# A change to a kernel

A Trainium2 kernel in raw Bass. Each change is traced through the code before it is run; then its result is given, and at the end why.

## The inputs

The reference program's inputs, by name, type and shape:

~~~text
x: float32 [8, 512, 256]
ctx_1024: float32 [8, 512, 256]
mask_BxS2_bf1: bool [8, 512]
L0_attn_W_q: float32 [256, 256]
L0_attn_W_k: float32 [256, 256]
L0_attn_W_v: float32 [256, 256]
L0_attn_W_g: float32 [256, 256]
L0_attn_W_o: float32 [256, 256]
L0_attn_log_decay: float32 [256]
L0_xattn_Wq: float32 [256, 1024]
L0_xattn_bq: float32 [1024]
L0_xattn_Wk: float32 [256, 1024]
L0_xattn_bk: float32 [1024]
L0_xattn_Wv: float32 [256, 1024]
L0_xattn_bv: float32 [1024]
L0_xattn_Wo: float32 [1024, 256]
L0_xattn_bo: float32 [256]
L0_ffn_fast_b: float32 [16, 16]
L0_ffn_w_fc: float32 [1024, 256]
L0_ffn_w_proj: float32 [256, 1024]
L0_ffn_u: float32 [1024, 16]
L0_ffn_v: float32 [16, 256]
L0_ffn_gate: float32 []
~~~

## The kernel

This version passes the check below. Parts that the changes do not touch are left out, as marked.

~~~python
from contextlib import ExitStack
import concourse.bass as bass
from concourse import mybir
ACT = mybir.ActivationFunctionType
ALU = mybir.AluOpType
AX = mybir.AxisListType
F32 = mybir.dt.float32
F32R = mybir.dt.float32r
BF16 = mybir.dt.bfloat16
U8 = mybir.dt.uint8
P = 128
B, T, D = 8, 512, 256
DK = D // P
NT = T // P
CHUNK = 32
HEADS, DH = 16, 64
HD = HEADS * DH
PAIRS = HEADS // 2
# ... lines 19 to 23 left out
LOWEST = -3e38
# ... lines 25 to 38 left out
def batch_cols(dram, b):
    v = dram.rearrange("(k p) (b t) -> b p k t", p=P, t=T)
    if isinstance(b, int):
        return v[b]
    return v[bass.ds(b, 1)].rearrange("b p k t -> (b p) k t")
def row_of(dram, b):
    return dram[b:b + 1, :] if isinstance(b, int) else dram[bass.ds(b, 1), :]
def decoder_layer(nc, a, out):
    x1_dram = nc.dram_tensor("x1_scratch", [D, B * T], F32, kind="Internal").ap()
    y2_dram = nc.dram_tensor("y2_scratch", [D, B * T], F32, kind="Internal").ap()
    with ExitStack() as whole:
# ... lines 50 to 60 left out
        ps = whole.enter_context(nc.psum_tensor("ps", [P, 8, T], F32))
        with ExitStack() as attention:
# ... lines 63 to 66 left out
            c["wo"] = sb(attention, "wo", [P, PAIRS, D], F32)
            c["bq"] = sb(attention, "bq", [P, PAIRS], F32)
            c["bk"] = sb(attention, "bk", [P, PAIRS], F32)
            c["bo"] = sb(attention, "bo", [P, DK], F32)
            c["bv"] = sb(attention, "bv", [P, 2, PAIRS], F32)
# ... lines 72 to 77 left out
def linear_attention_phase(nc, ctx, sb, a, c, ps, x1_dram):
# ... lines 79 to 96 left out
    v = sb(ctx, "v_tok", [P, NT, D], F32)
    s = sb(ctx, "s_masked", [P, NT, P], F32)
# ... lines 99 to 136 left out
    QO, G, VY, S, ST = ps[:, 0:2, :], ps[:, 2:4, :], ps[:, 4:6, :], ps[:, 6, :], ps[:, 7, :]
    with nc.Block() as block:
# ... lines 139 to 183 left out
        def _(pool):
# ... lines 185 to 194 left out
            for k in range(DK):
# ... lines 196 to 202 left out
                pool.tensor_tensor(c["wfc"][:, k], c["wfc"][:, k], wfc[:, k], ALU.add).then_inc(f_step, 1)
# ... lines 204 to 207 left out
        def _(act):
# ... lines 209 to 211 left out
            def front(b):
                act.wait_ge(g_ps, b + 1)
                if not (isinstance(b, int) and b == 0):
                    act.wait_ge(gate_used, b)
                act.activation(gate[:], G, ACT.Sigmoid).then_inc(g_out, 1)
                for m in range(DK):
                    act.wait_ge(qm_ps, 2 * b + m + 1)
                    if m == 0 and not (isinstance(b, int) and b == 0):
                        act.wait_ge(s_ps, b)
                    act.activation(qm[:, m], QO[:, m], ACT.Copy).then_inc(qm_out, 1)
            def square(b):
                act.wait_ge(dev_out, b + 1)
                if not (isinstance(b, int) and b == 0):
# ... lines 225 to 253 left out
        def _(dve):
# ... lines 255 to 257 left out
            def split_x(b, par):
                dve.wait_ge(x_in[par], 8 * (b - par) + 16)
                if not (isinstance(b, int) and b < 2):
# ... lines 261 to 283 left out
            for j in range(5):
                dve.tensor_scalar(nbit[:], bits[:, j, :], -1.0, 1.0, ALU.mult, ALU.add).then_inc(pow_step, 1)
                n += 1
                dve.wait_ge(pow_step, n)
                dve.scalar_tensor_tensor(out=factor[:], in0=bits[:, j, :], scalar=decay[:, j:j + 1],
                                         in1=nbit[:], op0=ALU.mult, op1=ALU.add).then_inc(pow_step, 1)
# ... lines 290 to 297 left out
            def finish_y(b, par):
                for m in range(DK):
                    dve.wait_ge(y_ps, 2 * b + m + 1)
                    if m == 0 and not (isinstance(b, int) and b == 0):
                        dve.wait_ge(dev_out, b)
                    dve.scalar_tensor_tensor(out=y[:, m], in0=x[:, par, m], scalar=2.0, in1=VY[:, m],
                                             op0=ALU.mult, op1=ALU.add).then_inc(y_out, 1)
                dve.wait_ge(y_out, 2 * b + 2)
                if not (isinstance(b, int) and b == 0):
                    dve.wait_ge(var_ps, b)
                dve.tensor_tensor(tile_sum[:], y[:, 0], y[:, 1], ALU.add).then_inc(y_sum_out, 1)
            def sum_squares(b):
                dve.wait_ge(sq_out, b + 1)
                dve.wait_ge(mean_ps, b + 1)
                dve.tensor_tensor(tile_sum[:], sq[:, 0], sq[:, 1], ALU.add).then_inc(sq_sum_out, 1)
            def subtract_mean(b):
                dve.wait_ge(mean_ps, b + 1)
                dve.wait_ge(y_out, 2 * b + 2)
                if not (isinstance(b, int) and b == 0):
# ... lines 317 to 319 left out
            def mask_scores(b):
                dve.wait_ge(s_ps, b + 1)
                if not (isinstance(b, int) and b == 0):
                    dve.wait_ge(o_ps, 2 * b)
                dve.tensor_tensor(s[:], S.rearrange("p (t n) -> p t n", n=P),
                                  dmask[:].rearrange("p (o n) -> p o n", o=1).to_broadcast([P, NT, P]),
                                  ALU.mult).then_inc(s_out, 1)
            def normalise(b):
# ... lines 328 to 330 left out
                if not (isinstance(b, int) and b == 0):
# ... lines 332 to 334 left out
            def gated(b):
                dve.wait_ge(o_ps, 2 * b + 2)
                dve.wait_ge(g_out, b + 1)
                if not (isinstance(b, int) and b == 0):
                    dve.wait_ge(y_ps, 2 * b)
                if not (isinstance(b, int) and b == 0):
# ... lines 341 to 358 left out
            def step(b, par, last):
# ... lines 360 to 366 left out
                if isinstance(b, int) and b == 1:
# ... lines 368 to 372 left out
            dve.tensor_tensor(scale[:], wabs[:, 0], wabs[:, 1], ALU.add).then_inc(f_sum, 1)
            gated(0)
            dve.wait_ge(f_abs, 2)
            dve.tensor_reduce(psc[:], wabs[:].rearrange("p k (j n) -> p n (k j)", n=D), AX.X, ALU.add).then_inc(f_sum, 1)
# ... lines 377 to 401 left out
        def _(pe):
# ... lines 403 to 411 left out
            def queries(b, par):
                if not (isinstance(b, int) and b == 0):
# ... lines 414 to 421 left out
            def gates(b, par):
                pe.wait_ge(x_split, 2 * b + 2)
                if not (isinstance(b, int) and b == 0):
# ... lines 425 to 428 left out
            def mean(b):
                pe.wait_ge(y_sum_out, b + 1)
                if not (isinstance(b, int) and b == 0):
# ... lines 432 to 436 left out
            def values(b, par, tiles):
                if not (isinstance(b, int) and b == 0):
                    pe.wait_ge(y_out, 2 * b)
                vb = VY.rearrange("p a (t n) -> p (a t) n", n=D)
                for t in tiles:
# ... lines 442 to 444 left out
            def scores(b, par):
                pe.wait_ge(qm_out, 2 * b + 2)
                if not (isinstance(b, int) and b == 0):
                    pe.wait_ge(s_out, b)
                for t in range(NT):
# ... lines 450 to 452 left out
            def attend(b):
                pe.wait_ge(s_out, b + 1)
                pe.wait_ge(v_out, 2 * b + 2)
                for m in range(DK):
                    for t in range(NT):
# ... lines 458 to 466 left out
            values(0, 0, range(NT))
            attend(0)
            def step(b, par):
# ... lines 470 to 475 left out
                values(b, par, range(1, NT))
# ... lines 477 to 507 left out
def cross_attention_phase(nc, ctx, sb, a, c, ps, x1_dram, y2_dram):
# ... lines 509 to 515 left out
    mask = sb(ctx, "mask", [P, T], F32)
    q1, q2, k1, k2 = (sb(ctx, n, [P, 2, 2, T], F32R) for n in ("q1", "q2", "k1", "k2"))
    v = sb(ctx, "v_b", [P, NT, HD], F32)
    prob = sb(ctx, "prob", [P, 2, NT * T], F32)
# ... lines 520 to 524 left out
    att = sb(ctx, "att", [P, PAIRS, T], F32)
    y2 = sb(ctx, "y2", [P, DK, T], F32)
    out_bias = sb(ctx, "out_bias", [P, DK], F32)
    junk = sb(ctx, "junk", [P, NT, T], BF16)
    mx = sb(ctx, "mx", [P, 2, 2, NT], F32)
    nm_hi, nm_lo = (sb(ctx, "nm_" + n, [P, 2, 2, NT], BF16) for n in ("hi", "lo"))
# ... lines 531 to 533 left out
    q_ps, q_hi_out, q_lo_out = sem("q_ps"), sem("q_hi_out"), sem("q_lo_out")
    k_ps, k_hi_out, k_lo_out, k_mask = sem("k_ps"), sem("k_hi_out"), sem("k_lo_out"), sem("k_mask")
    smax_ps, smax_out, nm_out = sem("smax_ps"), sem("smax_out"), sem("nm_out")
    row_ps, row_out = sem("row_ps"), sem("row_out")
    st_ps, exp_out, pv_ps, acc_out = sem("st_ps"), sem("exp_out"), sem("pv_ps"), sem("acc_out")
# ... lines 539 to 543 left out
    W0, W1, W2 = ps[:, 5, :], ps[:, 6, :], ps[:, 7, :]
    OWN = (slice(0, DH), slice(DH, P))
    OTHER = (OWN[1], OWN[0])
    MAX_ROW, MASK_ROW = (DH, 0), (DH + 32, 32)
    def per_pair(b, p):
        return b * PAIRS + p
    with nc.Block() as block:
        @block.sync
        def _(sp):
            def load(b):
                if not (isinstance(b, int) and b == 0):
                    sp.dma_start(raw_x, batch_cols(x1_dram, b)).then_inc(x_in, 16)
                    sp.dma_start(raw_c, batch_cols(a["cT"], b)).then_inc(ctx_in, 16)
                sp.dma_start(mask_u8[:], row_of(a["mask"], b).partition_broadcast(P)).then_inc(mask_in, 16)
# ... lines 558 to 580 left out
        def _(pool):
            def add_key_tiles(g, h, first):
                n = 4 * g + 2 * h
                pool.wait_ge(exp_out, n + 2)
                pool.tensor_tensor(half[:], prob[:, h, 0:2 * T], prob[:, h, 2 * T:4 * T],
                                   ALU.add).then_inc(acc_out, 1)
# ... lines 587 to 589 left out
                pool.tensor_tensor(acc[:, h, :], half[:, 0:T], half[:, T:2 * T], ALU.add).then_inc(acc_out, 1)
# ... lines 591 to 596 left out
            def batch(b, first, last):
                for p in range(PAIRS):
                    for h in range(2):
                        add_key_tiles(per_pair(b, p), h, first and p == 0)
                    if p == PAIRS - 3 and not last:
# ... lines 602 to 613 left out
        def _(act):
            act.preload_act_table_set("natural_log_exp_and_others")
            def exps(g, h, s, first):
                act.wait_ge(st_ps, 4 * g + 2 * h + s + 1)
                if not first and s == 0:
                    act.wait_ge(pv_ps, g)
                    act.wait_ge(acc_out, 4 * g - 2 + 2 * h)
                act.activation(prob[:, h, s * 2 * T:(s + 1) * 2 * T], ps[:, 2 * s:2 * s + 2, :], ACT.Exp,
                               scale=SCALE).then_inc(exp_out, 1)
# ... lines 623 to 629 left out
            def queries_hi(g, p):
                par = p % 2
                act.wait_ge(q_ps, g + 1)
                for h in range(2):
                    act.activation(q1[OWN[h], par, h, :], W0[OWN[h], :], ACT.Identity,
                                   bias=c["bq"][OWN[h], p:p + 1]).then_inc(q_hi_out, 1)
            def queries_twice(g, p):
                par = p % 2
                act.wait_ge(q_hi_out, 4 * g + 2)
                for h in range(2):
                    act.activation(q1[OTHER[h], par, h, :], f32(q1[OWN[h], par, h, :]), ACT.Copy).then_inc(q_hi_out, 1)
            def keys_hi(g, p):
                par = p % 2
                act.wait_ge(k_ps, g + 1)
                for h in range(2):
                    act.activation(k1[OWN[h], par, h, :], W1[OWN[h], :], ACT.Identity,
                                   bias=c["bk"][OWN[h], p:p + 1]).then_inc(k_hi_out, 1)
            def keys_twice(g, p):
                par = p % 2
                act.wait_ge(k_hi_out, 4 * g + 2)
                for h in range(2):
                    act.activation(k2[OWN[h], par, h, :], f32(k1[OWN[h], par, h, :]), ACT.Copy).then_inc(k_hi_out, 1)
            def values_out(b, first):
                if not first:
                    act.wait_ge(pv_ps, PAIRS * b)
                for i in range(2 * NT):
                    kt, n = divmod(i, 2)
                    act.wait_ge(v_ps, 8 * b + i + 1)
                    act.activation(v[:, kt, n * T:(n + 1) * T], (W0, W1)[i % 2], ACT.Copy).then_inc(v_out, 1)
            def round_inputs(b, first):
                if not first:
                    act.wait_ge(x_in, 16 * b)
                    act.wait_ge(k_ps, PAIRS * b)
                act.activation(x_hi[:], raw_x, ACT.Copy).then_inc(x_rounded, 1)
                if not first:
                    act.wait_ge(ctx_in, 16 * b)
                act.activation(c_hi[:], raw_c, ACT.Copy).then_inc(x_rounded, 1)
            def mask_rows(b, par):
                act.wait_ge(mask_done, b + 1)
                for h in range(2):
                    r = slice(MASK_ROW[h], MASK_ROW[h] + 1)
                    act.activation(k2[r, par, h, :], mask[r, :], ACT.Copy).then_inc(k_mask, 1)
            def max_row(g, p, h):
                r = slice(MAX_ROW[h], MAX_ROW[h] + 1)
                act.wait_ge(row_ps, 2 * g + h + 1)
                act.activation(q2[r, p % 2, h, :], W2[r, :], ACT.Copy).then_inc(row_out, 1)
            def project_pair(g, p):
                queries_hi(g, p)
                keys_hi(g, p)
                queries_twice(g, p)
                keys_twice(g, p)
            def batch(b, first, last):
                for p in range(PAIRS):
                    g = per_pair(b, p)
                    head = first and p == 0
                    nxt = not (last and p == PAIRS - 1)
                    nxt2 = not (last and p >= PAIRS - 2)
                    exps(g, 0, 0, head)
                    max_row(g, p, 1)
                    exps(g, 0, 1, head)
                    exps(g, 1, 0, head)
                    if not head:
                        reciprocal_estimate(g - 1, first and p == 1)
                    exps(g, 1, 1, head)
                    if p == 0:
                        values_out(b, first)
                        mask_rows(b, 1)
                    if nxt2:
                        project_pair(g + 2, (p + 2) % PAIRS)
                    if nxt:
                        max_row(g + 1, (p + 1) % PAIRS, 0)
                    if p == PAIRS - 3 and not last:
                        round_inputs(b + 1, False)
                    if p == PAIRS - 1 and not last:
                        mask_rows(b + 1, 0)
            round_inputs(0, True)
            act.wait_ge(consts, 6)
            project_pair(0, 0)
            project_pair(1, 1)
            mask_rows(0, 0)
            max_row(0, 0, 0)
            batch(0, True, False)
            with act.Fori(1, B - 1) as b:
                batch(b, False, False)
            batch(B - 1, False, True)
            reciprocal_estimate(PAIRS * B - 1, False)
        @block.vector
        def _(dve):
            scores_number = dve.alloc_register("scores_number")
            def first_split():
                dve.wait_ge(x_rounded, 1)
                dve.tensor_tensor(x_lo[:], raw_x, f32(x_hi[:]), ALU.subtract).then_inc(x_split, 1)
                dve.wait_ge(x_rounded, 2)
                dve.tensor_tensor(c_lo[:], raw_c, f32(c_hi[:]), ALU.subtract).then_inc(x_split, 1)
            def prepare_mask(b, first):
                dve.wait_ge(mask_in, 16 * b + 16)
                if not first:
                    dve.wait_ge(k_mask, 4 * b)
                dve.tensor_scalar(mask[:], mask_u8[:], 1.0, -MASKED, ALU.subtract, ALU.mult).then_inc(mask_done, 1)
                dve.wait_ge(mask_done, b + 1)
            def queries_lo(g, p):
                par = p % 2
                for h in range(2):
                    dve.wait_ge(q_hi_out, 4 * g + 2)
                    dve.scalar_tensor_tensor(out=q2[OWN[h], par, h, :], in0=W0[OWN[h], :],
                                             scalar=c["bq"][OWN[h], p:p + 1], in1=f32(q1[OWN[h], par, h, :]),
                                             op0=ALU.add, op1=ALU.subtract).then_inc(q_lo_out, 1)
            def keys_lo(g, p):
                par = p % 2
                for h in range(2):
                    dve.wait_ge(k_hi_out, 4 * g + 2)
# ... lines 741 to 758 stand in the diff
                                         in1=nm_hi[:, par, h, :], op0=ALU.mult,
                                         op1=ALU.subtract).then_inc(nm_out, 1)
            def normalise(b, g, p, first):
                dve.wait_ge(recip0_out, g + 1)
                dve.tensor_tensor(log_den[:], W2, recip0[:], ALU.mult).then_inc(newton, 1)
                dve.wait_ge(newton, 2 * g + 1)
                dve.scalar_tensor_tensor(out=recip[:], in0=log_den[:], scalar=2.0, in1=recip0[:],
                                         op0=ALU.subtract, op1=ALU.mult).then_inc(newton, 1)
                dve.wait_ge(newton, 2 * g + 2)
                dve.wait_ge(pv_ps, g + 1)
                if p == 0 and not first:
                    dve.wait_ge(o_ps, 2 * b)
                dve.scalar_tensor_tensor(out=att[:, p, :], in0=PV, scalar=-1.0, in1=recip[:], op0=ALU.mult,
                                         op1=ALU.mult).then_inc(att_out, 1)
            def projected_out(b, first):
                if first:
                    dve.wait_ge(bias_out, 1)
                dve.wait_ge(res_in, 16 * b + 16)
                if not first:
                    dve.wait_ge(stored, 16 * b)
                for m in range(DK):
                    dve.wait_ge(o_ps, 2 * b + m + 1)
                    dve.scalar_tensor_tensor(out=y2[:, m], in0=(W0, W1)[m], scalar=out_bias[:, m:m + 1],
                                             in1=x_res[:, m], op0=ALU.add, op1=ALU.add).then_inc(o_out, 1)
            def batch(b, first, last):
                for p in range(PAIRS):
                    g = per_pair(b, p)
                    nxt = not (last and p == PAIRS - 1)
                    nxt2 = not (last and p >= PAIRS - 2)
                    pn, bn = (p + 1, b) if p < PAIRS - 1 else (0, b + 1)
# ... lines 789 to 796 stand in the diff
                        normalise(b - 1, g - 1, PAIRS - 1, False)
                        projected_out(b - 1, isinstance(b, int) and b == 1)
                    if nxt2:
# ... lines 800 to 806 stand in the diff
            dve.wait_ge(consts, 6)
            dve.wait_ge(bias_ps, 1)
            dve.tensor_tensor(out_bias[:], ps[:, 0:DK, 0:1].rearrange("p m o -> p (m o)"), c["bo"][:],
                              ALU.add).then_inc(bias_out, 1)
# ... lines 811 to 819 stand in the diff
            with dve.Fori(2, B - 1) as b:
                batch(b, False, False)
            batch(B - 1, False, True)
            normalise(B - 1, PAIRS * B - 1, PAIRS - 1, False)
            projected_out(B - 1, False)
        @block.tensor
        def _(pe):
            def heads(bank, w, r_hi, r_lo, p):
                cols = slice(p * P, (p + 1) * P)
                return split_matmul(pe, bank, [(c[w + "_hi"][:, k, cols], c[w + "_lo"][:, k, cols],
                                                r_hi[:, k], r_lo[:, k]) for k in range(DK)])
            def queries(b, g, p):
                if p == 0:
                    pe.wait_ge(x_split, 2 * b + 2)
                heads(W0, "wq", x_hi, x_lo, p).then_inc(q_ps, 1)
            def keys(g, p):
# ... lines 836 to 843 stand in the diff
                pe.wait_ge(q_hi_out, 4 * g + 4)
                pe.wait_ge(k_lo_out, 2 * g + 2)
            def max_to_row(g, p, h):
                par, r = p % 2, slice(MAX_ROW[h], MAX_ROW[h] + 1)
                pe.wait_ge(nm_out, 4 * g + 2 * h + 2)
                for t in range(NT):
                    o = W2[r, t * P:(t + 1) * P]
                    pe.matmul(o, nm_hi[:, par, h, t:t + 1], c["ident"][:], start=True, stop=False)
                    mm = pe.matmul(o, nm_lo[:, par, h, t:t + 1], c["ident"][:], start=False, stop=True)
                mm.then_inc(row_ps, 1)
            def tile_scores(p, h, kt):
                par = p % 2
                cols = slice(kt * P, (kt + 1) * P)
                pe.matmul(ps[:, kt, :], k1[:, par, h, cols], q1[:, par, h, :], start=True, stop=False)
                return pe.matmul(ps[:, kt, :], k2[:, par, h, cols], q2[:, par, h, :], start=False, stop=True)
            def banks_free(g, h, s, first):
                if not (first and h == 0):
                    pe.wait_ge(exp_out, 4 * g + 2 * h + s - 1)
            def scores(g, p, h, s, first):
                banks_free(g, h, s, first)
                tile_scores(p, h, 2 * s)
                tile_scores(p, h, 2 * s + 1).then_inc(st_ps, 1)
            def weighted_values(p, kt):
                for h in range(2):
                    cols = slice((2 * p + h) * DH, (2 * p + h + 1) * DH)
                    mm = pe.matmul(PV[OWN[h], :], v[:, kt, cols], prob[:, h, kt * T:(kt + 1) * T],
                                   start=(kt == 0), stop=(kt == NT - 1))
                return mm
            def sums(g):
                pe.wait_ge(acc_out, 4 * g + 4)
                for h in range(2):
                    mm = pe.matmul(W2[OWN[h], :], c["ones_w"][:, 0:DH], acc[:, h, :], start=True, stop=True)
                mm.then_inc(den_ps, 1)
            def values(b):
# ... lines 878 to 884 stand in the diff
                        (c_hi[:, k, kt * P:(kt + 1) * P], c_lo[:, k, kt * P:(kt + 1) * P],
                         c["wv_hi"][:, k, n * T:(n + 1) * T], c["wv_lo"][:, k, n * T:(n + 1) * T])
                        for k in range(DK)]).then_inc(v_ps, 1)
            def project(b, tail):
                pe.wait_ge(att_out, PAIRS * b + PAIRS)
                for m in range(DK):
                    if not tail:
                        pe.wait_ge(v_out, 8 * b + 15 + m)
                    full_matmul(pe, (W0, W1)[m], [(c["wo"][:, p, m * P:(m + 1) * P], att[:, p, :])
                                                  for p in range(PAIRS)]).then_inc(o_ps, 1)
            def batch(b, first, last):
                for p in range(PAIRS):
                    g = per_pair(b, p)
                    nxt = not (last and p == PAIRS - 1)
                    nxt2 = not (last and p >= PAIRS - 2)
                    pn = (p + 1) % PAIRS
                    head = first and p == 0
                    pe.wait_ge(row_out, 2 * g + 1)
                    pe.wait_ge(k_hi_out, 4 * g + 4)
                    pe.wait_ge(q_lo_out, 2 * g + 2)
                    if p < 2:
                        pe.wait_ge(k_mask, 4 * b + 2 * p + 2)
# ... lines 907 to 930 stand in the diff
                        if not first:
                            project(b - 1, False)
                    if nxt2:
                        if p == 0:
                            pe.wait_ge(v_out, 8 * b + 8)
# ... lines 936 to 945 stand in the diff
                    pe.wait_ge(exp_out, 4 * g + 3)
# ... lines 947 to 976 stand in the diff
            mm.then_inc(bias_ps, 1)
            for g in range(2):
                if g:
                    pe.wait_ge(q_lo_out, 2)
                    pe.wait_ge(k_lo_out, 2)
                queries(0, g, g)
                keys(g, g)
            pe.wait_ge(bias_out, 1)
# ... lines 985 to 995 stand in the diff
                batch(b, False, False)
            batch(B - 1, False, True)
            sums(PAIRS * B - 1)
            project(B - 1, True)
def ffn_phase(nc, ctx, sb, a, c, ps, y2_dram, out):
    def sem(name):
        return ctx.enter_context(nc.semaphore("c_" + name))
    w_hi = sb(ctx, "wfc_hi", [P, DK, HID], F32R)
    w_lo = sb(ctx, "wfc_lo", [P, DK, HID], F32R)
    tern = sb(ctx, "tern_r", [P, HK, D], F32R)
    pscale = c["pscale"]
    def sems(*names):
        return [sem(n) for n in names]
    y2 = c["y2"]
    dev2, sq2 = (sb(ctx, n, [P, DK, T], F32) for n in ("dev2", "sq2"))
    est2, inv2, rs2 = (sb(ctx, n + "2", [P, T], F32) for n in ("est", "inv", "rs"))
    y2_sum, sq2_sum, y3_sum, sq3_sum = (sb(ctx, n, [P, T], F32) for n in ("y2_sum", "sq2_sum", "y3_sum", "sq3_sum"))
    x2 = sb(ctx, "x2", [P, 2, DK, T], F32)
    x_hi, x_lo = (sb(ctx, "cx_" + n, [P, 2, DK, T], F32R) for n in ("hi", "lo"))
    RH = 4
    r = sb(ctx, "relu", [P, RH, T], F32)
    rr = sb(ctx, "relu2", [P, RH, T], F32)
    h_hi, h_lo = (sb(ctx, "h_" + n, [P, HK, T], F32R) for n in ("hi", "lo"))
    y3 = sb(ctx, "y3", [P, DK, T], F32)
    dev3, sq3, x3 = (sb(ctx, n, [P, DK, T], F32) for n in ("dev3", "sq3", "x3"))
    est3, inv3, rs3 = (sb(ctx, n + "3", [P, T], F32) for n in ("est", "inv", "rs"))
    y_in, stored, w_round, w_split, tern_out = sems("y_in", "stored", "w_round", "w_split", "tern_out")
    mean2_ps, dev2_out, sq2_out, var2_ps, est2_out, rs2_out, x2_out = sems(
        "mean2_ps", "dev2_out", "sq2_out", "var2_ps", "est2_out", "rs2_out", "x2_out")
    mean3_ps, dev3_out, sq3_out, var3_ps, est3_out, rs3_out, x3_out = sems(
        "mean3_ps", "dev3_out", "sq3_out", "var3_ps", "est3_out", "rs3_out", "x3_out")
    y2_sum_out, sq2_sum_out, y3_sum_out, sq3_sum_out = sems(
        "y2_sum_out", "sq2_sum_out", "y3_sum_out", "sq3_sum_out")
    x_split, h_ps, relu_out, hi_out, rr_out, lo_out, p_ps, y3_out = sems(
        "x_split", "h_ps", "relu_out", "hi_out", "rr_out", "lo_out", "p_ps", "y3_out")
    HIDDEN = [ps[:, i, :] for i in (0, 1, 2, 7)]
    STAT3, STAT2 = ps[:, 3, :], ps[:, 4, :]
    OUT = ps[:, 5:7, :]
    def both(tile):
        return tile[:].rearrange("p (o t) -> p o t", o=1).to_broadcast([P, DK, T])
    with nc.Block() as block:
        @block.sync
        def _(sp):
            def load(b):
                sp.dma_start(y2[:], batch_cols(y2_dram, b)).then_inc(y_in, 16)
            def store(b):
                sp.wait_ge(x3_out, b + 1)
                sp.dma_start(batch_cols(out, b), x3[:]).then_inc(stored, 16)
            sp.wait_ge(dev2_out, 1)
            load(1)
            sp.wait_ge(dev2_out, 2)
            load(2)
            with sp.Fori(3, B) as b:
                sp.wait_ge(dev2_out, b)
                load(b)
                store(b - 3)
            for b in (B - 3, B - 2, B - 1):
                store(b)
            sp.wait_ge(stored, 16 * B)
        @block.gpsimd
        def _(pool):
            pool.tensor_copy(tern[:], c["tern"][:]).then_inc(tern_out, 1)
            def batch(b, first):
                for i in range(HK):
                    pool.wait_ge(relu_out, HK * b + i + 1)
                    if not (first and i < RH):
                        pool.wait_ge(lo_out, HK * b + i - RH + 1)
                    n = i % RH
                    pool.tensor_tensor(rr[:, n, :], r[:, n, :], r[:, n, :], ALU.mult).then_inc(rr_out, 1)
            batch(0, True)
            with pool.Fori(1, B) as b:
                batch(b, False)
        @block.scalar
        def _(act):
            def norm_square(dev, sq, dev_out, sq_out, sum_out, b, first):
                act.wait_ge(dev_out, b + 1)
                if not first:
                    act.wait_ge(sum_out, b)
                act.activation(sq[:], dev[:], ACT.Square).then_inc(sq_out, 1)
            def norm_root(stat, norm, sems, b, first):
# ... lines 1076 to 1124 left out
        def _(dve):
            def add_tiles(total, tiles, total_out, read, b, first):
                if not first:
                    dve.wait_ge(read, b)
                dve.tensor_tensor(total[:], tiles[:, 0], tiles[:, 1], ALU.add).then_inc(total_out, 1)
# ... lines 1130 to 1149 left out
            def inverse_root(norm, est_out, rs_out, b):
                stat, est, inv, rs = norm
                dve.wait_ge(est_out, 3 * b + 3)
                dve.scalar_tensor_tensor(out=rs[:], in0=stat, scalar=c["eps"][:, 0:1], in1=inv[:], op0=ALU.add,
                                         op1=ALU.mult).then_inc(rs_out, 1)
                dve.wait_ge(rs_out, 2 * b + 1)
                dve.scalar_tensor_tensor(out=rs[:], in0=rs[:], scalar=-3.0, in1=est[:], op0=ALU.add,
                                         op1=ALU.mult).then_inc(rs_out, 1)
                dve.wait_ge(rs_out, 2 * b + 2)
            def normalise2(b, par, first):
                inverse_root((STAT2, est2, inv2, rs2), est2_out, rs2_out, b)
                if not (isinstance(b, int) and b < 2):
# ... lines 1162 to 1165 left out
                if not (isinstance(b, int) and b < 2):
# ... lines 1167 to 1175 left out
            def residual(b, par, first):
                for m in range(DK):
# ... lines 1178 to 1180 left out
                    dve.scalar_tensor_tensor(out=y3[:, m], in0=OUT[:, m], scalar=pscale[:, m:m + 1],
                                             in1=x2[:, par, m], op0=ALU.mult, op1=ALU.add).then_inc(y3_out, 1)
# ... lines 1183 to 1243 left out
        def _(pe):
# ... lines 1245 to 1268 left out
            def project(b, m, tiles):
                for k in tiles:
# ... lines 1271 to 1274 left out
                if tiles[-1] == HK - 1:
# ... lines 1276 to 1311 left out
def kernel(**inputs):
# ... lines 1313 to 1322 left out
    arrays = {
        "xT": i["x"].reshape(B * T, D).T, "cT": i["ctx_1024"].reshape(B * T, D).T,
        "mask": i["mask_BxS2_bf1"].view(np.uint8),
# ... lines 1326 to 1345 left out
~~~

## The check

Each version is built for the chip and then run in the instruction-level simulator with its race detector on. The run must end, and the outputs must be finite and agree with the reference within bounds. A version can fail by a data race, a semaphore race, a deadlock, NaN or inf, wrong values, a read of memory that it has not written, or a refusal by the build. The simulator fills memory that was never written with NaN and refuses most reads of bytes that still belong to an earlier tile. The race detector takes semaphore waits and drains, with what follows from them, as order. Queue order serves between TensorE's matmuls and transposes, except in the row-tile case below; on another engine it does not order a compute instruction's write after an earlier compute instruction's read, whatever the distance. It also counts as data races, when nothing orders them, two engines on one PSUM bank and 32-partition quadrant, reads included; two matmuls from different row tiles of one tiling mode into one bank and quadrant; and two Pool instructions in which different Q7 cores both read or both write the same 16 partitions, the cores being counted from each operand's start partition. A wait on an engine's compute instruction covers its earlier compute instructions. Most reads of SBUF or PSUM bytes last written under another tensor's name are refused, padding included.

## Change 1, to the kernel above

~~~diff
--- before.py
+++ after.py
@@ -741,18 +741,19 @@
                     dve.scalar_tensor_tensor(out=k1[OTHER[h], par, h, :], in0=W1[OWN[h], :],
                                              scalar=c["bk"][OWN[h], p:p + 1], in1=f32(k1[OWN[h], par, h, :]),
                                              op0=ALU.add, op1=ALU.subtract).then_inc(k_lo_out, 1)
-            def maxima(b, g, p, h, tiles):
+            def maxima(b, g, p, tiles):
                 for t in tiles:
-                    if isinstance(b, int):
-                        dve.wait_ge(smax_ps, 8 * g + NT * h + t + 1)
-                    else:
-                        dve.wait_ge(smax_ps, scores_number)
-                        dve.reg_add(scores_number, scores_number, 1)
-                    dve.tensor_tensor_reduce(junk[:, t, :], (W0, W1)[t % 2], mask[:], 1.0, LOWEST, ALU.add, ALU.max,
-                                             mx[:, p % 2, h, t:t + 1]).then_inc(smax_out, 1)
+                    for h in range(2):
+                        if isinstance(b, int):
+                            dve.wait_ge(smax_ps, 8 * g + 2 * t + h + 1)
+                        else:
+                            dve.wait_ge(smax_ps, scores_number)
+                            dve.reg_add(scores_number, scores_number, 1)
+                        dve.tensor_tensor_reduce(junk[:, 2 * (t % 2) + h, :], (W0, W1)[h], mask[:], 1.0, LOWEST, ALU.add, ALU.max,
+                                                 mx[:, p % 2, h, t:t + 1]).then_inc(smax_out, 1)
             def negate_maxima(g, p, h):
                 par = p % 2
-                dve.wait_ge(smax_out, 8 * g + NT * (h + 1))
+                dve.wait_ge(smax_out, 8 * g + 2 * NT)
                 dve.tensor_scalar(nm_hi[:, par, h, :], mx[:, par, h, :], -1.0, None, ALU.mult).then_inc(nm_out, 1)
                 dve.wait_ge(nm_out, 4 * g + 2 * h + 1)
                 dve.scalar_tensor_tensor(out=nm_lo[:, par, h, :], in0=mx[:, par, h, :], scalar=-1.0,
@@ -789,8 +790,7 @@
                     if p == PAIRS - 1 and not last:
                         prepare_mask(b + 1, False)
                     if nxt:
-                        maxima(bn, g + 1, pn, 0, range(NT))
-                        negate_maxima(g + 1, pn, 0)
+                        maxima(bn, g + 1, pn, range(NT - 1))
                     if p > 0:
                         normalise(b, g - 1, p - 1, first)
                     elif not first:
@@ -800,7 +800,8 @@
                         queries_lo(g + 2, (p + 2) % PAIRS)
                         keys_lo(g + 2, (p + 2) % PAIRS)
                     if nxt:
-                        maxima(bn, g + 1, pn, 1, range(NT))
+                        maxima(bn, g + 1, pn, (NT - 1,))
+                        negate_maxima(g + 1, pn, 0)
                         negate_maxima(g + 1, pn, 1)
             first_split()
             prepare_mask(0, True)
@@ -811,9 +812,9 @@
             for g in range(2):
                 queries_lo(g, g)
                 keys_lo(g, g)
-            for h in range(2):
-                maxima(0, 0, 0, h, range(NT))
-                negate_maxima(0, 0, h)
+            maxima(0, 0, 0, range(NT))
+            negate_maxima(0, 0, 0)
+            negate_maxima(0, 0, 1)
             batch(0, True, False)
             batch(1, False, False)
             dve.reg_mov(scores_number, 8 * (per_pair(2, 0) + 1) + 1)
@@ -836,8 +837,11 @@
                 heads(W1, "wk", c_hi, c_lo, p).then_inc(k_ps, 1)
             def max_scores(g, p, h, t):
                 par = p % 2
-                pe.matmul((W0, W1)[t % 2], q1[:, par, h, t * P:(t + 1) * P], k1[:, par, h, :],
+                pe.matmul((W0, W1)[h], q1[OWN[h], par, h, t * P:(t + 1) * P], k1[OWN[h], par, h, :],
                           start=True, stop=True).then_inc(smax_ps, 1)
+            def max_tile(g, p, t):
+                for h in range(2):
+                    max_scores(g, p, h, t)
             def maxima_read(g, n):
                 pe.wait_ge(smax_out, 8 * g + n)
             def operands_ready(g):
@@ -878,7 +882,7 @@
                 for i in range(2 * NT):
                     kt, n = divmod(i, 2)
                     if i < 2:
-                        maxima_read(PAIRS * b + 1, 3 + i)
+                        maxima_read(PAIRS * b + 1, 5 + i)
                     else:
                         pe.wait_ge(v_out, 8 * b + i - 1)
                     split_matmul(pe, (W0, W1)[i % 2], [
@@ -907,24 +911,22 @@
                     scores(g, p, 0, 0, head)
                     if nxt:
                         operands_ready(g + 1)
-                        maxima_read(g, 7)
-                        max_scores(g + 1, pn, 0, 0)
+                        maxima_read(g, 8)
+                        max_tile(g + 1, pn, 0)
                     banks_free(g, 0, 1, head)
                     tile_scores(p, 0, 2)
                     max_to_row(g, p, 1)
                     tile_scores(p, 0, 3).then_inc(st_ps, 1)
                     if nxt:
-                        maxima_read(g, 8)
-                        max_scores(g + 1, pn, 0, 1)
-                        maxima_read(g + 1, 1)
-                        max_scores(g + 1, pn, 0, 2)
+                        maxima_read(g + 1, 2)
+                        max_tile(g + 1, pn, 1)
                     pe.wait_ge(row_out, 2 * g + 2)
                     scores(g, p, 1, 0, head)
                     if not head:
                         sums(g - 1)
                     if nxt:
-                        maxima_read(g + 1, 2)
-                        max_scores(g + 1, pn, 0, 3)
+                        maxima_read(g + 1, 4)
+                        max_tile(g + 1, pn, 2)
                     scores(g, p, 1, 1, head)
                     if p == 0:
                         values(b)
@@ -936,10 +938,10 @@
                             if not first:
                                 pe.wait_ge(o_out, 2 * b - 1)
                         else:
-                            maxima_read(g + 1, 3)
+                            maxima_read(g + 1, 5)
                         queries(b if p < PAIRS - 2 else b + 1, g + 2, (p + 2) % PAIRS)
                         if p > 0:
-                            maxima_read(g + 1, 4)
+                            maxima_read(g + 1, 6)
                         elif not first:
                             pe.wait_ge(o_out, 2 * b)
                         keys(g + 2, (p + 2) % PAIRS)
@@ -947,30 +949,21 @@
                     if not head:
                         pe.wait_ge(att_out, g)
                     weighted_values(p, 0)
+                    weighted_values(p, 1)
+                    if nxt:
+                        if nxt2:
+                            pe.wait_ge(q_lo_out, 2 * g + 6)
+                            pe.wait_ge(k_lo_out, 2 * g + 6)
+                        else:
+                            maxima_read(g + 1, 6)
+                        max_tile(g + 1, pn, 3)
+                    pe.wait_ge(exp_out, 4 * g + 4)
+                    weighted_values(p, 2)
+                    weighted_values(p, 3).then_inc(pv_ps, 1)
                     if nxt:
                         if not head:
                             pe.wait_ge(newton, 2 * g - 1)
                         max_to_row(g + 1, pn, 0)
-                    weighted_values(p, 1)
-                    if nxt:
-                        if nxt2:
-                            pe.wait_ge(q_lo_out, 2 * g + 6)
-                        max_scores(g + 1, pn, 1, 0)
-                    pe.wait_ge(exp_out, 4 * g + 4)
-                    weighted_values(p, 2)
-                    if nxt:
-                        if nxt2:
-                            pe.wait_ge(k_lo_out, 2 * g + 6)
-                        else:
-                            maxima_read(g + 1, 4)
-                        max_scores(g + 1, pn, 1, 1)
-                    if nxt:
-                        maxima_read(g + 1, NT + 1)
-                        max_scores(g + 1, pn, 1, 2)
-                    weighted_values(p, 3).then_inc(pv_ps, 1)
-                    if nxt:
-                        maxima_read(g + 1, NT + 2)
-                        max_scores(g + 1, pn, 1, 3)
             for m in range(DK):
                 mm = full_matmul(pe, ps[:, m, 0:2], [(c["wo"][:, p, m * P:(m + 1) * P], c["bv"][:, :, p])
                                                      for p in range(PAIRS)])
@@ -985,11 +978,10 @@
             pe.wait_ge(q_hi_out, 4)
             pe.wait_ge(q_lo_out, 4)
             pe.wait_ge(k_lo_out, 4)
-            for h in range(2):
-                for t in range(NT):
-                    if h or t > 1:
-                        maxima_read(0, NT * h + t - 1)
-                    max_scores(0, 0, h, t)
+            for t in range(NT):
+                if t:
+                    maxima_read(0, 2 * t)
+                max_tile(0, 0, t)
             max_to_row(0, 0, 0)
             batch(0, True, False)
             with pe.Fori(1, B - 1) as b:
~~~

### Trace

1. The diff, in order.
   - `maxima` walks t outer and h inner. It reads `(W0, W1)[h]` and writes `junk[:, 2*(t%2)+h]` and `mx[..., h, t]`. Its `smax_ps` target is 8g+2t+h+1.
   - `negate_maxima` waits for `smax_out` 8g+8 for both heads.
   - DVE `batch`: tiles 0..2, then normalise and the lo parts, then tile 3 and both negations. The start-up code matches.
   - `max_scores` contracts only `OWN[h]` (64 rows) into `(W0, W1)[h]`. `max_tile` issues both heads.
   - `values` waits for 5+i. PE `batch` has new read counts, and tile 3 now sits after `weighted_values(p, 1)`. `max_to_row(g+1, pn, 0)` moves to the end. The PE start-up loop uses 2t.

2. Operands of the new matmul. Stationary is [64,128], moving [64,512], and output is one full bank of 512 fp32. Partitions start at 0 or 64, so the row tiles are legal positions, and the output start is 0. `q1[OWN[h]]` and `k1[OWN[h]]` are written by `queries_hi` and `keys_hi` under those names. `operands_ready(g+1)` waits for `q_hi_out` 4(g+1)+4 before the first tile.

3. Are the values still right? Before, `q1` held hi twice and `k1` held hi and lo, so the maximum came from q_hi·(k_hi+k_lo). Now it comes from q_hi·k_hi. The full scores in `tile_scores` are untouched, and the maximum is only a shift, common to numerator and denominator of each query. A slightly different shift cancels, and the exponent stays close to zero or below. Both heads still reduce every key, since N is all 512.

4. Do different row tiles share a bank? h=0 (rows 0–63) always goes to W0 and h=1 (rows 64–127) always to W1. `queries`, `keys`, `values` and `project` contract 128 rows, so they are another tiling mode. `max_to_row` contracts 128 rows with one output column, into W2. No two row tiles of the 64-row mode meet in one bank.

5. Can the h=1 increment of `smax_ps` meet the DVE wait meant for h=0? The matmuls may overlap, but the Trainium skill (TensorE page, packing small matmuls) says that matmuls on different tiles start and end in program order, so one increment on the last is sound. For g=1, t=0 the counts are 9 for h=0 and 10 for h=1, and DVE waits for 9 then 10. A detector stricter about row tiles would be the remaining risk here; the check says that a wait on an engine's compute instruction covers its earlier compute instructions.

6. DVE register path. `scores_number` starts at 8·17+1 = 137 for batch 2, p=0, t=0, h=0 of pair 17. PE produces 137 with exactly that matmul. Each pair advances it by 8, three tiles (6) and then one (2). The last batch is an int and uses the formula: for g=57, t=0, h=0 it is 457, matching.

7. W0/W1 reuse in a middle pair, g=10 (b=1, p=2), next pair 11.
   - Tile 0 waits `smax_out` 88: all eight reads of pair 10 done. Tile 1 waits 90, tile 2 waits 92.
   - `queries` of pair 12 into W0 waits 93, the (t=2,h=0) read. `keys` into W1 waits 94, the (t=2,h=1) read.
   - Tile 3 waits `q_lo_out` 26 and `k_lo_out` 26, which are pair 12's last lo parts (2·12+2). Those DVE reads themselves waited for `q_hi_out` and `k_hi_out`, so the ScalarE reads of W0 and W1 are finished too.
   - Both waits stand before both matmuls of tile 3, so neither bank is touched early.

8. p=0, g=8b. `values` i=0 waits 8(g+1)+5 and i=1 waits +6: W0 and W1 of tile 2 read. Later i wait for `v_out`. `project(b-1)` waits `v_out` 8b+7 and 8b+8. Then queries wait for `o_out` 2b-1 and keys for 2b. In the first batch `v_out` 8 covers both banks. All closed.

9. Last batch, p=6: `nxt2` is false, so tile 3 waits `maxima_read(g+1, 6)`, both reads of tile 2. p=7 has no tile. The final `project` waits `att_out` 64, which comes after all maxima on DVE.

10. `junk` has four slots, and tile 2 rewrites those of tile 0 within one pair. Is that ordered? The DVE waits for `smax_ps` 8g+5, whose matmul followed PE's wait for `smax_out` 8g+4, so tiles 0 and 1 are complete. Tile 3 rewrites tile 1's slots, covered by the same chain. Across pairs, `negate_maxima` waits 8g+8. During start-up PE waits 2t, giving 4 before tile 2.

11. `mx`, `nm` and `mask`. `mx` of parity g is rewritten at g+2, after DVE waited `nm_out` 4(g+1)+1, which covers both earlier negations. `nm_hi` of g is reread by `max_to_row(g, p, 1)` in iteration g, while its rewrite for g+2 follows DVE waits on score matmuls issued later on PE. `prepare_mask` follows the `smax_out` 8g+8 wait, so the mask's earlier DVE reads are done. `nm_out` counts remain 4g+1..4g+4 in order.

12. W2. The newton wait moves with `max_to_row(g+1, pn, 0)`. `sums(g-1)` writes W2 after `row_out` 2g+2. DVE's read of it is newton 2g-1, which itself followed `recip0_out`. The head has `row_out` 2. `row_ps` order (g,0),(g,1) is unchanged.

13. Probability reads. `weighted_values` 0 and 1 follow `exp_out` 4g+3 (both heads' first halves). Tiles 2 and 3 follow 4g+4. PV's start/stop group is interrupted only by matmuls in other banks, and `att_out` g still precedes it.

14. Deadlock? In iteration g, DVE takes tiles 0–2, whose PE side waits only for earlier maxima, `acc_out` 4g and exps. Then `normalise(g-1)` needs `recip0_out`, supplied after `exps(g,1,0)`, and `pv_ps` g from iteration g-1. Lo parts need ScalarE's `project_pair(g+2)`, which needs `st_ps` 4g+4 and `q_ps`, both issued by PE before tile 3. Tile 3 then releases the negations, `max_to_row(g+1,·,0)`, ScalarE `max_row` and the next `scores`. At p=0 `att_out` 8b needs only `normalise`, ahead of DVE's `projected_out`. No cycle. At start-up DVE runs its lo parts, then all tiles, as PE does.

15. q1/k1 overwrite by `queries_hi(g+2)` and `keys_hi(g+2)` follows `exps(g,1,1)` and so `st_ps` 4g+4, after all score matmuls of pair g. The sync lines between 558 and 580 are left out and nothing is drawn from them.

16. Weighing. No count or bank use fails. The riskiest new access is the pair of 64-row matmuls sharing `smax_ps`; separate banks through `(W0, W1)[h]` and in-order completion close it. The next riskiest is tile 3 over queries and keys, closed by `pe.wait_ge(k_lo_out, 2 * g + 6)` beside the q wait. The forecast is a pass.

Verdict before the run: it passes the check (chance of passing: 83 in 100).

### Result

The version passed the check. It also gave the right result on a Trainium2 chip.

## Why change 1 passed

A near version failed with a data race:

~~~text
RaceCondition: Single-core race (core 0)
WRITE(junk) without proper synchronization with prior op WRITE(junk) which is DVE instruction #161, but this WRITE is only synchronized with DVE instructions through #160.
Prior Instruction I-2537 : DVE TENSOR_TENSOR_REDUCE_ADD_MAX wait:S[b_smax_ps]>=1 out=[dt.bfloat16@junk_set:[[2048, 128], [1, 512]], dt.float32@mx_set:[[16, 128], [1, 1]]] in=[dt.float32@ps_set+2560:[[4096, 128], [1, 512]], dt.float32@mask_set:[[512, 128], [1, 512]], -300000000000000000000000000000000000000, 1] isa_opcode=174 verify=True op_name=TENSOR_TENSOR_REDUCE_ADD_MAX rd1_en=True subdim=0 shape=CustomDveShape.TTSS imm2=0.0 row=1 perf_max=0 stateful=False 
[cut]
~~~

From that version to this one:

~~~diff
--- before.py
+++ after.py
@@ -750,5 +750,5 @@
                             dve.wait_ge(smax_ps, scores_number)
                             dve.reg_add(scores_number, scores_number, 1)
-                        dve.tensor_tensor_reduce(junk[:, t, :], (W0, W1)[h], mask[:], 1.0, LOWEST, ALU.add, ALU.max,
+                        dve.tensor_tensor_reduce(junk[:, 2 * (t % 2) + h, :], (W0, W1)[h], mask[:], 1.0, LOWEST, ALU.add, ALU.max,
                                                  mx[:, p % 2, h, t:t + 1]).then_inc(smax_out, 1)
             def negate_maxima(g, p, h):
~~~

The easiest place to break is the scratch output `junk`. `max_tile` issues h=0 and h=1 with no wait on `smax_out` between them, so the DVE wait for h=1 (`smax_ps` 8g+2t+2) says nothing about the DVE instruction for h=0 having finished. Two such writes need different bytes. `junk[:, 2 * (t % 2) + h, :]` gives slots 0,1 for even t and 2,3 for odd t. Slots return at t+2, and the PE wait before that tile (`maxima_read(g + 1, 4)` for tile 2; `maxima_read(0, 2 * t)` at start-up) orders the earlier writes first.

The near version wrote `junk[:, t, :]` for both heads. Its message names the prior write, waiting `b_smax_ps`>=1 and reading `ps_set+2560`, which is 5 × 512, bank 5 or `W0`: tile 0, h=0 of pair 0. The later write is not named; it is likely h=1 of that tile, synchronised only through #160 while the prior one is #161.

The rule is the check's: between two compute instructions on an engine other than TensorE, queue order is no synchronisation. The former kernel used `junk[:, t, :]` too, but the heads' writes to one t lay NT tiles apart, with `maxima_read` waits between.

The trace in hindsight. The forecast was right. Step 10 decided it: four slots, with tile 2 ordered after tiles 0 and 1 through `smax_out` 8g+4. It did not state the nearest pair, h=0 and h=1 of one tile, which only the `+ h` separates; step 16 ranked the row tiles as the riskiest instead.

Step 14 is false in "waits only for earlier maxima, `acc_out` 4g and exps": PE also waits for `operands_ready(g + 1)` before tile 0 and `row_out` 2g+2 before tile 2. Those depend on lo parts and negations from earlier DVE iterations, so no cycle follows.

The pass settles the doubt of step 5 for the simulator's check; the separate chip run gave the right result. Step 15 set aside the left-out sync lines.

To carry over. When a loop reorder makes two VectorE writes adjacent, give their scratch outputs separate slots unless a wait or an explicit drain orders them, and check that each slot's next reuse follows a wait or an explicit drain covering its last write.
